# A change to a kernel

A Trainium2 kernel in Tile for eight cores. Each change is traced through the code before it is run; then its result is given, and at the end why.

## The inputs

From the reference program:

~~~python
kernel_name = 'mk_decoder_preln_d1_seqx_r4_672255'
~~~

The reference program's inputs, by name, type and shape, before any split over the cores:

~~~text
x: bfloat16 [32, 112, 256]
ctx_1024: bfloat16 [32, 375, 256]
L0_attn_W_qkv: bfloat16 [256, 768]
L0_attn_W_out: bfloat16 [256, 256]
L0_xattn_Wq: bfloat16 [256, 256]
L0_xattn_Wkv: bfloat16 [256, 512]
L0_xattn_Wo: bfloat16 [256, 256]
L0_xattn_rel_bias: bfloat16 [32, 16]
L0_ffn_router_w: bfloat16 [8, 256]
L0_ffn_gate_w: bfloat16 [8, 256, 512]
L0_ffn_gate_b: bfloat16 [8, 512]
L0_ffn_up_w: bfloat16 [8, 256, 512]
L0_ffn_up_b: bfloat16 [8, 512]
L0_ffn_down_w: bfloat16 [8, 512, 256]
L0_ffn_down_b: bfloat16 [8, 256]
~~~

## The kernel

This version passes the check below.

~~~python
import numpy as np
import ml_dtypes
import concourse.bass as bass
from concourse import mybir
BF = mybir.dt.bfloat16
F32 = mybir.dt.float32
AF = mybir.ActivationFunctionType
OP = mybir.AluOpType
AX = mybir.AxisListType
PSUM = bass.MemoryType.PSUM
B, S, D, KC, H = 4, 112, 256, 375, 16
T = B * S
CH = [(0, 128), (128, 128), (256, 119)]
RUNS = [[15, 0], [14, 21], [13, 48], [12, 66], [11, 80], [10, 89], [9, 96], [8, 100], [7, 104], [6, 105], [5, 106],
        [4, 107], [3, 108], [2, 109], [1, 110], [0, 111], [17, 112], [18, 113], [19, 114], [20, 115], [21, 116],
        [22, 117], [23, 118], [24, 119], [25, 123], [26, 127], [27, 134], [28, 143], [29, 157], [30, 175], [31, 202]]
NF = 512
NWARM = 8
RC_LO, RC_HI = 1e-25, 1e20
MULC = (0, 1, 2)
ORDER = [8 * g + 2 * r + p for r in range(4) for g in range(2) for p in range(2)]
def input_shard_spec():
    sh = (("core_a", "core_b", "hbm"), None, None)
    return {"x": sh, "ctx_1024": sh}
def _table(parts):
    off, o = {}, 0
    for n, a in parts.items():
        off[n] = (o, a.shape[1])
        o += a.shape[1]
    return np.concatenate(list(parts.values()), 1).astype(ml_dtypes.bfloat16), off
def _consts():
    c = {}
    c["ident"] = np.eye(128, dtype=np.float32)
    j = np.zeros((128, 112), np.float32)
    j[np.arange(112), 111 - np.arange(112)] = 1
    c["rev"] = j
    k = np.arange(128)[:, None]
    q = np.arange(112)[None, :]
    c["cmask"] = np.where((k <= q) & (k > q - 64), 0.0, -1e30).astype(np.float32)
    d = {}
    oh = np.zeros((32, NF), np.float32)
    for n, (bk, i0) in enumerate(RUNS):
        i1 = RUNS[n + 1][1] if n + 1 < len(RUNS) else NF
        oh[bk, i0:i1] = 1
    d["oh"] = oh
    return _table(c), _table(d)
def kernel(tc, ins, outs):
    nc = tc.nc
    (cb_np, off), (db_np, off2) = _consts()
    cdram = nc.inline_tensor(cb_np, name="cbtab")
    ddram = nc.inline_tensor(db_np, name="dbtab")
    fscr = [nc.dram_tensor(f"fscr{i}", [H, NF], BF) for i in range(2)]
    x, ctx = ins["x"], ins["ctx_1024"]
    V, A, G, PE = nc.vector, nc.scalar, nc.gpsimd, nc.tensor
    with tc.tile_pool(name="per", bufs=1) as per, tc.tile_pool(name="wk", bufs=3) as wk:
        x_sb = per.tile([S, B, D], BF, name="x_sb")
        nc.sync.dma_start(out=x_sb[:], in_=x.rearrange("b s d -> s b d"))
        relb = per.tile([32, H], BF, name="relb")
        nc.scalar.dma_start(out=relb[:], in_=ins["L0_xattn_rel_bias"][:, :])
        cb2 = per.tile([32, db_np.shape[1]], BF, name="cb2")
        nc.scalar.dma_start(out=cb2[:], in_=ddram[:, :])
        cb = per.tile([128, cb_np.shape[1]], BF, name="cb")
        nc.scalar.dma_start(out=cb[:], in_=cdram[:, :])
        wqkv = per.tile([128, 2, 768], BF, name="wqkv")
        nc.sync.dma_start(out=wqkv[:], in_=ins["L0_attn_W_qkv"].rearrange("(k p) n -> p k n", p=128))
        A.preload_act_table_set("natural_log_exp_and_others")
        ctx_sb = per.tile([128, 12, D], BF, name="ctx_sb")
        cf = ctx.rearrange("b k d -> (b k) d")
        nc.sync.dma_start(out=ctx_sb[:, 0:4, :], in_=cf[0:512, :].rearrange("(c p) d -> p c d", p=128))
        wkv = per.tile([128, 2, 512], BF, name="wkv")
        nc.sync.dma_start(out=wkv[:], in_=ins["L0_xattn_Wkv"].rearrange("(k p) n -> p k n", p=128))
        w256 = {}
        for n in ["L0_xattn_Wq", "L0_attn_W_out", "L0_xattn_Wo"]:
            w256[n] = per.tile([128, 2, 256], BF, name=n)
            nc.sync.dma_start(out=w256[n][:], in_=ins[n].rearrange("(k p) n -> p k n", p=128))
        nc.sync.dma_start(out=ctx_sb[:, 4:8, :], in_=cf[512:1024, :].rearrange("(c p) d -> p c d", p=128))
        nc.sync.dma_start(out=ctx_sb[:, 8:11, :], in_=cf[1024:1408, :].rearrange("(c p) d -> p c d", p=128))
        nc.sync.dma_start(out=ctx_sb[:92, 11, :], in_=cf[1408:1500, :])
        rw = per.tile([8, D], BF, name="rw")
        nc.sync.dma_start(out=rw[:], in_=ins["L0_ffn_router_w"][:, :])
        gbr = per.tile([64, 128], BF, name="gbr")
        nc.sync.dma_start(out=gbr[:32, :], in_=ins["L0_ffn_gate_b"].rearrange("e (c p) -> (e c) p", p=128))
        nc.sync.dma_start(out=gbr[32:, :], in_=ins["L0_ffn_up_b"].rearrange("e (c p) -> (e c) p", p=128))
        db = per.tile([8, D], BF, name="db")
        nc.sync.dma_start(out=db[:], in_=ins["L0_ffn_down_b"][:, :])
        wg = per.tile([128, 8, 2, 512], BF, name="wg")
        wu = per.tile([128, 8, 2, 512], BF, name="wu")
        wd = per.tile([128, 8, 4, 256], BF, name="wd")
        def C(n, p=128):
            o, w = off[n]
            return cb[:p, o:o + w]
        def C2(n, p=32):
            o, w = off2[n]
            return cb2[:p, o:o + w]
        ident, rev, cm0 = C("ident"), C("rev", 112), C("cmask", S)
        warm = per.tile([128, 512], BF, name="warm")
        V.memset(warm[:], 0.0)
        rcall = per.tile([S, 8, H], F32, name="rcall")
        ones = per.tile([S, S], BF, name="ones")
        G.memset(ones[:], 1.0)
        ysb = {0: per.tile([S, 2 * D + 16], BF, name="y0"), 2: per.tile([S, 2 * D], BF, name="y2")}
        every = {0: per.tile([S, 8, 2 * D + 16], BF, name="every0"), 2: per.tile([S, 8, 2 * D], BF, name="every2")}
        G.memset(ysb[0][:, 2 * D:], 0.0)
        eps = per.tile([128, 1], F32, name="eps")
        V.memset(eps[:], 1e-5)
        identf = per.tile([112, 112], F32, name="identf")
        va = per.tile([S, B, H, 17], BF, name="va")
        vx = per.tile([128, B, 3, H, 17], BF, name="vx")
        ctxT = per.tile([128, 2, 1536], BF, name="ctxT")
        kxT = per.tile([128, 2, 1536], BF, name="kxT")
        G.memset(va[:, :, :, 16:17], 1.0)
        G.memset(vx[:, :, :, :, 16:17], 1.0)
        G.memset(ctxT[:, :, 1500:], 0.0)
        NP = 5
        Pbuf = [per.tile([128, H * S + 16], BF, name=f"P{i}") for i in range(NP)]
        for p in Pbuf:
            G.memset(p[:, H * S:], 0.0)
        pcount = [0]
        EBm = per.tile([128, 3, H, S], BF, name="EBm")
        x2 = per.tile([S, B, D], F32, name="x2")
        x3 = per.tile([S, B, D], F32, name="x3")
        wqm = per.tile([128, 2, 2, 256], BF, name="wqm")
        wxm = per.tile([128, 2, 2, 256], BF, name="wxm")
        G.memset(wqm[:], 0.0)
        G.memset(wxm[:], 0.0)
        q2 = per.tile([128, 2, B, 2, S], BF, name="q2")
        kT = per.tile([128, 2, T], BF, name="kT")
        xnT = per.tile([128, 2, T], BF, name="xnT")
        xn3T = per.tile([128, 2, T], BF, name="xn3T")
        rwT = per.tile([128, 2, 8], F32, name="rwT")
        gub = per.tile([128, 64], F32, name="gub")
        gates = per.tile([S, B, 8], F32, name="gates")
        gT = per.tile([8, B, 128], BF, name="gT")
        G.memset(gT[:], 0.0)
        def newton_rsqrt(dst, var, tag, n):
            vv = wk.tile([S, n], F32, name="nv" + tag)
            t1 = wk.tile([S, n], F32, name="nt" + tag)
            I32 = mybir.dt.int32
            V.tensor_scalar(out=vv[:], in0=var, scalar1=1e-5, scalar2=None, op0=OP.add)
            V.tensor_scalar(out=t1[:].bitcast(I32), in0=vv[:].bitcast(I32), scalar1=1, scalar2=None, op0=OP.logical_shift_right)
            V.tensor_scalar(out=dst.bitcast(I32), in0=t1[:].bitcast(I32), scalar1=-1, scalar2=0x5F3759DF, op0=OP.mult, op1=OP.add)
            for _ in range(3):
                V.tensor_tensor(out=t1[:], in0=dst, in1=dst, op=OP.mult)
                V.scalar_tensor_tensor(out=t1[:], in0=t1[:], scalar=-0.5, in1=vv[:], op0=OP.mult, op1=OP.mult)
                V.scalar_tensor_tensor(out=dst, in0=t1[:], scalar=1.5, in1=dst, op0=OP.add, op1=OP.mult)
        E = mybir.EngineType
        from contextlib import ExitStack
        with ExitStack() as es:
            pM = es.enter_context(tc.tile_pool(name="pM", bufs=2, space=PSUM))
            pO = es.enter_context(tc.tile_pool(name="pO", bufs=2, space=PSUM))
            es2 = ExitStack()
            pS = es2.enter_context(tc.tile_pool(name="pS", bufs=2, space=PSUM))
            def misc(shape, dt):
                return pM.tile(shape, dt, name="misc")
            evi = [0]
            def evac(out, in_, eng=None):
                if eng is None:
                    eng = "AV"[evi[0] % 2]
                    evi[0] += 1
                (A.copy if eng == "A" else V.tensor_copy)(out=out, in_=in_)
            for i in range(2 * NWARM):
                wt = pS.tile([128, 2, 512], F32, name="Sp")
                wr = warm[:] if i < NWARM else x_sb[:, 0:2].rearrange("p b d -> p (b d)")
                PE.matmul(wt[:, 0, :], lhsT=wr[:, 0:128], rhs=wr, start=True, stop=True)
            relp = per.tile([32, 4, 2, 2], BF, name="relp")
            V.tensor_copy(out=relp[:], in_=relb[:].rearrange("b (g r p) -> b r g p", g=2, r=4, p=2))
            ft = misc([H, NF], F32)
            PE.matmul(ft[:], lhsT=relp[:].rearrange("b r g p -> b (r g p)"), rhs=C2("oh"), start=True, stop=True)
            fsb = per.tile([H, 2, NF], BF, name="fsb")
            A.copy(out=fsb[:, 0], in_=ft[:])
            A.activation(out=fsb[:, 1], in_=ft[:], func=AF.Exp)
            for i in range(2):
                nc.sync.dma_start(out=fscr[i][:, :], in_=fsb[:, i])
            for c, (o, n) in enumerate(CH):
                nc.sync.dma_start(out=EBm[:n, c], in_=bass.AP(tensor=fscr[int(c in MULC)], offset=o, ap=[[1, n], [NF, H], [1, S]]))
            for e in range(8):
                nc.sync.dma_start(out=wg[:, e], in_=ins["L0_ffn_gate_w"][e].rearrange("(k p) f -> p k f", p=128))
                nc.sync.dma_start(out=wu[:, e], in_=ins["L0_ffn_up_w"][e].rearrange("(k p) f -> p k f", p=128))
                nc.sync.dma_start(out=wd[:, e], in_=ins["L0_ffn_down_w"][e].rearrange("(k p) f -> p k f", p=128))
            st1 = per.tile([S, B, 6], F32, name="st1")
            mv1 = per.tile([S, B, 2], F32, name="mv1")
            rs1 = per.tile([S, B], F32, name="rs1")
            for b in range(B):
                V.bn_stats(out=st1[:, b], in_=x_sb[:, b])
            for b in range(B):
                V.bn_aggr(out=mv1[:, b], in_=st1[:, b])
            A.activation(out=rs1[:], in_=mv1[:, :, 1], func=AF.Ln, bias=eps[:S, :], scale=1.0)
            A.activation(out=rs1[:], in_=rs1[:], func=AF.Exp, scale=-0.5)
            xn1 = per.tile([S, B, D], BF, name="xn1")
            for bb in range(2):
                tp = misc([128, 2, 2, S], BF)
                for i in range(2):
                    b = 2 * bb + i
                    xn = xn1[:, b]
                    V.tensor_scalar(out=xn, in0=x_sb[:, b], scalar1=mv1[:, b, 0:1], scalar2=rs1[:, b:b + 1], op0=OP.subtract, op1=OP.mult)
                    for k in range(2):
                        PE.transpose(tp[:, k, i, :], xn[:, 128 * k:128 * k + 128], ident[:S, :S])
                evac(xnT[:, :, 2 * bb * S:2 * (bb + 1) * S], tp[:].rearrange("p k i s -> p k (i s)"))
            for k in range(2):
                for par in range(2):
                    eng = V if k == 0 else G
                    eng.tensor_copy(out=wqm[:, par, k].rearrange("p (h j d) -> p h j d", j=2, d=16)[:, :, par],
                                    in_=wqkv[:, k, 0:256].rearrange("p (h j d) -> p h j d", j=2, d=16)[:, :, par])
                    G.tensor_copy(out=wxm[:, par, k].rearrange("p (h j d) -> p h j d", j=2, d=16)[:, :, par],
                                  in_=w256["L0_xattn_Wq"][:, k].rearrange("p (h j d) -> p h j d", j=2, d=16)[:, :, par])
            def qkv_q(g, par):
                ps = (pO.tile([128, 512], F32, name="O") if par else misc([128, 512], F32))
                for k in range(2):
                    PE.matmul(ps[:, :T], lhsT=wqm[:, par, k, 128 * g:128 * g + 128], rhs=xnT[:, k, :], start=k == 0, stop=k == 1)
                evac(q2[:, g, :, par, :], ps[:, :T].rearrange("p (b s) -> p b s", b=B))
            def qkv_k(g):
                ps = misc([128, 512], F32)
                for k in range(2):
                    PE.matmul(ps[:, :T], lhsT=wqkv[:, k, 256 + 128 * g:384 + 128 * g], rhs=xnT[:, k, :], start=k == 0, stop=k == 1)
                evac(kT[:, g, :], ps[:, :T])
            def qkv_v(bb):
                ps = misc([S, 2, D], F32)
                for i in range(2):
                    b = 2 * bb + i
                    for k in range(2):
                        PE.matmul(ps[:, i], lhsT=xnT[:, k, b * S:(b + 1) * S], rhs=wqkv[:, k, 512:], start=k == 0, stop=k == 1)
                evac(va[:, 2 * bb:2 * bb + 2, :, 0:16], ps[:].rearrange("p i (h d) -> p i h d", h=H))
            for g in range(2):
                for par in range(2):
                    qkv_q(g, par)
                qkv_k(g)
            def ctx_tr(i4):
                tp = misc([128, 2, 4, 128], BF)
                for j in range(4):
                    i = 4 * i4 + j
                    n = 128 if i < 11 else 92
                    for k in range(2):
                        PE.transpose(tp[:, k, j, :n], ctx_sb[:n, i, 128 * k:128 * k + 128], ident[:n, :n])
                w = 512 if i4 < 2 else 476
                evac(ctxT[:, :, 512 * i4:512 * i4 + w], tp[:].rearrange("p k j s -> p k (j s)")[:, :, :w], "V")
            def ctx_k(i, g):
                o = 512 * i
                ps = misc([128, 512], F32)
                for k in range(2):
                    PE.matmul(ps[:], lhsT=wkv[:, k, 128 * g:128 * g + 128], rhs=ctxT[:, k, o:o + 512], start=k == 0, stop=k == 1)
                evac(kxT[:, g, o:o + 512], ps[:], "A")
            vxf = vx[:].rearrange("p b c h d -> p (b c) h d")
            def ctx_v(j):
                ps = misc([128, 2, D], F32)
                for ii in range(2):
                    b, c = divmod(2 * j + ii, 3)
                    o = b * KC + CH[c][0]
                    for k in range(2):
                        PE.matmul(ps[:, ii], lhsT=ctxT[:, k, o:o + 128], rhs=wkv[:, k, 256:], start=k == 0, stop=k == 1)
                evac(vxf[:, 2 * j:2 * j + 2, :, 0:16], ps[:].rearrange("p i (h d) -> p i h d", h=H), "A")
            def ctx_gen():
                for i in range(3):
                    ctx_tr(i)
                    yield
                    for g in range(2):
                        ctx_k(i, g)
                        yield
                    for j in ((0,), (1, 2), (3, 4, 5))[i]:
                        ctx_v(j)
                        yield
            def bias_gen():
                V.tensor_copy(out=identf[:], in_=ident[:112, :112])
                tb = misc([128, 2, 8], BF)
                for k in range(2):
                    PE.transpose(tb[:, k, :], rw[:, 128 * k:128 * k + 128], ident[:8, :8])
                V.tensor_copy(out=rwT[:], in_=tb[:])
                yield
                tb = misc([128, 64], BF)
                PE.transpose(tb[:], gbr[:], ident[:64, :64])
                V.tensor_copy(out=gub[:], in_=tb[:])
                yield
            def transp(src, dst, perm, eng):
                tp = misc([128, 2, S], BF)
                for k in range(2):
                    PE.transpose(tp[:, k, :], src[:, 128 * k:128 * k + 128], perm)
                evac(dst, tp[:], eng)
            def normalise(O, idx):
                On = wk.tile([S, D], BF, name="On")
                rc = rcall[:, idx]
                V.reciprocal(out=rc, in_=O[:S, :, 16])
                V.tensor_tensor(out=On[:].rearrange("p (h d) -> p h d", h=H), in0=O[:S, :, 0:16],
                                in1=rc.unsqueeze(2).to_broadcast([S, H, 16]), op=OP.mult)
                return On
            def outproj(OT, w, res, dst):
                ps = misc([S, D], F32)
                for k in range(2):
                    PE.matmul(ps[:], lhsT=OT[:, k, :], rhs=w256[w][:, k, :], start=k == 0, stop=k == 1)
                V.tensor_tensor(out=dst, in0=ps[:], in1=res, op=OP.add)
            def stats(src, tag):
                st = wk.tile([S, 6], F32, name="st" + tag)
                mv = wk.tile([S, 2], F32, name="mv" + tag)
                V.bn_stats(out=st[:], in_=src)
                V.bn_aggr(out=mv[:], in_=st[:])
                return mv
            qxs = [per.tile([128, 2, 2, S], BF, name=f"qx{b}") for b in range(B)]
            def chain_S(b, O, On=None):
                On = On or normalise(O, b)
                yield
                OT = wk.tile([128, 2, S], BF, name="OT")
                transp(On, OT[:], ident[:S, :S], "V")
                yield
                outproj(OT, "L0_attn_W_out", x_sb[:, b], x2[:, b])
                mv = stats(x2[:, b], "2")
                rs = wk.tile([S, 1], F32, name="rs2")
                A.activation(out=rs[:], in_=mv[:, 1:2], func=AF.Ln, bias=eps[:S, :], scale=1.0)
                A.activation(out=rs[:], in_=rs[:], func=AF.Exp, scale=-0.5)
                yield
                xn = wk.tile([S, D], BF, name="xn")
                V.tensor_scalar(out=xn[:], in0=x2[:, b], scalar1=mv[:, 0:1], scalar2=rs[:, 0:1], op0=OP.subtract, op1=OP.mult)
                yield
                xnT2 = wk.tile([128, 2, S], BF, name="xnT2")
                transp(xn, xnT2[:], rev, "V")
                yield
                ps = misc([128, 2, 2, S], F32)
                for g in range(2):
                    for par in range(2):
                        for k in range(2):
                            PE.matmul(ps[:, g, par], lhsT=wxm[:, par, k, 128 * g:128 * g + 128], rhs=xnT2[:, k, :], start=k == 0, stop=k == 1)
                evac(qxs[b][:], ps[:], "V")
                yield
            def chain_X(b, O, On=None):
                On = On or normalise(O, 4 + b)
                yield
                OT = wk.tile([128, 2, S], BF, name="OT")
                transp(On, OT[:], rev, "V")
                yield
                outproj(OT, "L0_xattn_Wo", x2[:, b], x3[:, b])
                mv = stats(x3[:, b], "3")
                yield
                rs = wk.tile([S, 1], F32, name="rs3")
                if b < 2:
                    A.activation(out=rs[:], in_=mv[:, 1:2], func=AF.Ln, bias=eps[:S, :], scale=1.0)
                    A.activation(out=rs[:], in_=rs[:], func=AF.Exp, scale=-0.5)
                else:
                    newton_rsqrt(rs[:], mv[:, 1:2], "3", 1)
                xf = wk.tile([S, D], F32, name="xf")
                V.tensor_scalar(out=xf[:], in0=x3[:, b], scalar1=mv[:, 0:1], scalar2=rs[:, 0:1], op0=OP.subtract, op1=OP.mult)
                yield
                tp = misc([128, 2, S], F32)
                for k in range(2):
                    PE.transpose(tp[:, k, :], xf[:, 128 * k:128 * k + 128], identf[:])
                xfT = wk.tile([128, 2, S], F32, name="xfT", bufs=4)
                evac(xfT[:], tp[:], "A")
                G.tensor_copy(out=xn3T[:, :, b * S:(b + 1) * S], in_=xfT[:])
                yield
                if b < 2 or not fast[0]:
                    yield from route(b, xfT)
                else:
                    routes.append(route(b, xfT))
            def route(b, xfT):
                lg = misc([S, 8], F32)
                for k in range(2):
                    PE.matmul(lg[:], lhsT=xfT[:, k, :], rhs=rwT[:, k, :], start=k == 0, stop=k == 1)
                m8 = wk.tile([S, 8], F32, name="m8")
                V.max(out=m8[:], in_=lg[:])
                lgs = wk.tile([S, 8], F32, name="lgs")
                V.tensor_scalar(out=lgs[:], in0=lg[:], scalar1=m8[:, 0:1], scalar2=None, op0=OP.subtract)
                mk = wk.tile([S, 8], F32, name="mk")
                V.tensor_scalar(out=mk[:], in0=lg[:], scalar1=m8[:, 1:2], scalar2=None, op0=OP.is_ge)
                ex = wk.tile([S, 8], F32, name="ex")
                zs = wk.tile([S, 1], F32, name="zs")
                if b < 2:
                    A.activation(out=ex[:], in_=lgs[:], func=AF.Exp, accum_out=zs[:])
                    yield
                else:
                    th = wk.tile([S, 8], F32, name="th")
                    dn = wk.tile([S, 8], F32, name="dn")
                    A.activation(out=th[:], in_=lgs[:], func=AF.Tanh, scale=0.5)
                    yield
                    V.tensor_scalar(out=dn[:], in0=th[:], scalar1=-1.0, scalar2=1.0, op0=OP.mult, op1=OP.add)
                    V.reciprocal(out=dn[:], in_=dn[:])
                    V.scalar_tensor_tensor(out=ex[:], in0=th[:], scalar=1.0, in1=dn[:], op0=OP.add, op1=OP.mult)
                    V.tensor_reduce(out=zs[:], in_=ex[:], axis=AX.X, op=OP.add)
                em = wk.tile([S, 8], F32, name="em")
                V.tensor_tensor(out=em[:], in0=mk[:], in1=ex[:], op=OP.mult)
                sm = wk.tile([S, 1], F32, name="sm")
                V.tensor_reduce(out=sm[:], in_=em[:], axis=AX.X, op=OP.add)
                V.scalar_tensor_tensor(out=sm[:], in0=zs[:], scalar=1e-9, in1=sm[:], op0=OP.mult, op1=OP.add)
                V.reciprocal(out=sm[:], in_=sm[:])
                V.tensor_scalar(out=gates[:, b], in0=em[:], scalar1=sm[:, 0:1], scalar2=None, op0=OP.mult)
                yield
                gp = misc([8, S], F32)
                PE.transpose(gp[:], gates[:, b], identf[:])
                V.tensor_copy(out=gT[:, b, :S], in_=gp[:])
                yield
            units = [("S", b, 0) for b in range(B)] + [("X", b, c) for b in range(B) for c in range(3)]
            Ps, Os, Sps = {}, {}, {}
            def score(hs):
                kind, b, c = units[hs // 2]
                t = hs % 2
                Sp = pS.tile([128, 2, 512], F32, name="Sp")
                Sps[hs] = Sp
                n = S if kind == "S" else CH[c][1]
                addb = kind == "S" or c not in MULC
                if addb:
                    for rr in range(2):
                        bb = cm0.unsqueeze(1).to_broadcast([S, 4, S]) if kind == "S" else EBm[:n, c, 8 * t + 4 * rr:8 * t + 4 * rr + 4]
                        PE.matmul(Sp[:, rr, :448].rearrange("p (h s) -> p h s", h=4), lhsT=ident[:n, :], rhs=bb, start=True, stop=False, skip_group_check=True)
                for g in range(2):
                    for rr in range(2):
                        r = 2 * t + rr
                        if kind == "S":
                            kk = kT[32 * r:32 * r + 32, g, b * S:(b + 1) * S]
                            qq = q2[32 * r:32 * r + 32, g, b]
                        else:
                            o = b * KC + CH[c][0]
                            kk = kxT[32 * r:32 * r + 32, g, o:o + n]
                            qq = qxs[b][32 * r:32 * r + 32, g]
                        PE.matmul(Sp[:n, rr, 224 * g:224 * g + 224], lhsT=kk, rhs=qq.rearrange("p j s -> p (j s)"),
                                  start=not addb, stop=True, skip_group_check=True)
            def expo(hs):
                kind, b, c = units[hs // 2]
                t = hs % 2
                n = S if kind == "S" else CH[c][1]
                if t == 0:
                    Ps[hs // 2] = Pbuf[pcount[0] % NP]
                    pcount[0] += 1
                P = Ps[hs // 2]
                A.activation(out=P[:n, t * 896:(t + 1) * 896].rearrange("p (a c) -> p a c", a=2),
                             in_=Sps[hs][:n, :, :448], func=AF.Exp, scale=0.25 if kind == "S" else 1.0)
            def mult(hs):
                kind, b, c = units[hs // 2]
                if kind == "S" or c not in MULC:
                    return
                t = hs % 2
                n = CH[c][1]
                P = Ps[hs // 2]
                (G if c == 0 else V).tensor_tensor(out=P[:n, t * 896:(t + 1) * 896].rearrange("p (h s) -> p h s", h=8),
                                                       in0=P[:n, t * 896:(t + 1) * 896].rearrange("p (h s) -> p h s", h=8),
                                                       in1=EBm[:n, c, 8 * t:8 * t + 8], op=OP.mult)
            avn = {}
            def av(hs):
                kind, b, c = units[hs // 2]
                t = hs % 2
                key = (kind, b)
                if key not in Os:
                    Os[key] = pO.tile([128, H, 17], F32, name="O")
                    avn[key] = 0
                tot = 2 if kind == "S" else 6
                O, P = Os[key], Ps[hs // 2]
                n = S if kind == "S" else CH[c][1]
                for pos in range(8 * t, 8 * t + 8):
                    h = ORDER[pos]
                    vv = va[:, b, h, :] if kind == "S" else vx[:n, b, c, h, :]
                    PE.matmul(O[:, h, :], lhsT=P[:n, pos * S:pos * S + 128], rhs=vv, start=avn[key] == 0 and pos == 8 * t,
                              stop=avn[key] == tot - 1, skip_group_check=True)
                avn[key] += 1
                if avn[key] == tot:
                    chains.append(chain_S(b, O) if kind == "S" else chain_X(b, O))
                    owner[id(chains[-1])] = key
            chains, owner, routes, fast = [], {}, [], [True]
            done = set()
            def advance(lst, k=99):
                for gen in list(lst)[:k]:
                    try:
                        next(gen)
                    except StopIteration:
                        lst.remove(gen)
                        done.add(owner.get(id(gen)))
            bg = [bias_gen()]
            qkv_v(0)
            cx = [ctx_gen()]
            vdone = [False]
            pend_mult, pend_av = [], []
            NH = 2 * len(units)
            score(0)
            hs = 0
            step = 0
            scored = 1
            while hs < NH or pend_av or pend_mult:
                assert step < 200
                advance(chains)
                while scored <= hs + 1 and scored < NH:
                    kind, b, c = units[scored // 2]
                    if not (kind == "S" or ("S", b) in done):
                        break
                    score(scored)
                    scored += 1
                did = None
                if hs < scored and hs < NH:
                    expo(hs)
                    did = hs
                    hs += 1
                for h2 in pend_mult:
                    mult(h2)
                    k2 = units[h2 // 2]
                    pend_av.append((step + (4 if k2[0] == "X" and k2[2] == 0 else 1), h2))
                pend_mult = [did] if did is not None else []
                for it in [p for p in pend_av if p[0] <= step]:
                    pend_av.remove(it)
                    av(it[1])
                if step == 0:
                    qkv_v(1)
                else:
                    advance(cx, 1)
                    advance(bg, 1)
                step += 1
            xchains = list(chains)
            es2.close()
            pG = es.enter_context(tc.tile_pool(name="pG", bufs=4, space=PSUM))
            def moe_group(b0, nb, side):
                t0, n = b0 * S, nb * S
                acc = wk.tile([S, 2, D], F32, name="acc", bufs=2)
                hbuf = {}
                def down(e):
                    h = hbuf.pop(e)
                    if e == 0:
                        Z = pO.tile([128, 2, D], F32, name="O")
                        for i in range(nb):
                            PE.matmul(Z[:, i, :], lhsT=gT[:, b0 + i, :], rhs=db[:], start=i == 0, stop=True, skip_group_check=True)
                        V.tensor_tensor(out=acc[:], in0=Z[:S], in1=x3[:, b0:b0 + nb], op=OP.add)
                    Y = pO.tile([128, 2, D], F32, name="O")
                    for i in range(nb):
                        for f in range(4):
                            PE.matmul(Y[:, i, :], lhsT=h[:, f, i * S:i * S + 128], rhs=wd[:, e, f, :], start=i == 0 and f == 0,
                                      stop=f == 3, skip_group_check=True)
                        dst = ysb[b0][:, i * D:(i + 1) * D] if e == 7 else acc[:, i]
                        V.scalar_tensor_tensor(out=dst, in0=Y[:S, i, :], scalar=gates[:, b0 + i, e:e + 1], in1=acc[:, i], op0=OP.mult, op1=OP.add)
                for e in range(8):
                    h = wk.tile([128, 4, 224 + 16], BF, name="h", bufs=3)
                    sl = wk.tile([128, 4, n], BF, name="sl", bufs=2)
                    G.memset(h[:, :, n:n + 16], 0.0)
                    for f in range(4):
                        gu = pG.tile([128, 2, 256], F32, name="gu")
                        for j, w in enumerate((wg, wu)):
                            for k in range(2):
                                PE.matmul(gu[:, j, :n], lhsT=w[:, e, k, 128 * f:128 * f + 128], rhs=xn3T[:, k, t0:t0 + n],
                                          start=k == 0, stop=k == 1)
                        A.activation(out=sl[:, f, :], in_=gu[:, 0, :n], func=AF.Silu, bias=gub[:, 4 * e + f:4 * e + f + 1])
                        V.scalar_tensor_tensor(out=h[:, f, :n], in0=gu[:, 1, :n], scalar=gub[:, 32 + 4 * e + f:33 + 4 * e + f],
                                               in1=sl[:, f, :], op0=OP.add, op1=OP.mult)
                        if f % 2 == 0:
                            continue
                        advance(side)
                    hbuf[e] = h
                    if e:
                        down(e - 1)
                down(7)
                if fast[0] and b0 == 0:
                    while side:
                        advance(side)
                    flag()
                send(b0, nb)
            def flag():
                ok = wk.tile([S, 8, H], F32, name="ok")
                okr = wk.tile([S, 1], F32, name="okr")
                okb = wk.tile([S, 1], BF, name="okb")
                V.tensor_scalar(out=ok[:], in0=rcall[:], scalar1=RC_LO, scalar2=None, op0=OP.is_ge)
                V.scalar_tensor_tensor(out=ok[:], in0=rcall[:], scalar=RC_HI, in1=ok[:], op0=OP.is_le, op1=OP.mult)
                V.tensor_reduce(out=okr[:], in_=ok[:], axis=AX.XY, op=OP.min)
                V.tensor_copy(out=okb[:], in_=okr[:])
                rk = wk.tile([32, H], F32, name="rk")
                rkr = wk.tile([32, 1], F32, name="rkr")
                rkb = wk.tile([32, 1], BF, name="rkb")
                V.tensor_scalar(out=rk[:], in0=relb[:], scalar1=-20.0, scalar2=None, op0=OP.is_ge)
                V.scalar_tensor_tensor(out=rk[:], in0=relb[:], scalar=20.0, in1=rk[:], op0=OP.is_le, op1=OP.mult)
                V.tensor_reduce(out=rkr[:], in_=rk[:], axis=AX.X, op=OP.min)
                V.tensor_copy(out=rkb[:], in_=rkr[:])
                ps = misc([S, 1], F32)
                PE.matmul(ps[:], lhsT=ones[:], rhs=okb[:], start=True, stop=False)
                PE.matmul(ps[:], lhsT=ones[:32, :], rhs=rkb[:], start=False, stop=True)
                V.tensor_scalar(out=ysb[0][:, 2 * D:2 * D + 1], in0=ps[:], scalar1=S + 32 - 0.5, scalar2=None, op0=OP.is_lt)
            o = outs[0].rearrange("(r b) s d -> s r b d", r=8)
            def send(b0, nb):
                ev, y_sb = every[b0], ysb[b0]
                with tc.collective(replica_groups=[list(range(8))], shared_outs=[ev[:]], sems=1) as cc:
                    (recv,) = cc.sems
                    cc.remote_dma_broadcast_einops(ev[:], y_sb[:], remote_sem=recv, repeat="R p f -> S p R f")
                    cc.wait_inc(recv, 16, acquire=[ev[:]])
                for i in range(nb):
                    (nc.scalar if i and b0 else nc.sync).dma_start(out=o[:, :, b0 + i, :], in_=ev[:, :, i * D:(i + 1) * D])
            def moe_pass(side):
                moe_group(0, 2, side)
                while side:
                    advance(side)
                moe_group(2, 2, [])
            while xchains:
                advance(xchains)
            moe_pass(routes)
            fast[0] = False
            fl = per.tile([1, 1], F32, name="fl")
            fli = per.tile([1, 1], mybir.dt.int32, name="fli")
            V.tensor_reduce(out=fl[:], in_=every[0][0:1, :, 2 * D:2 * D + 1], axis=AX.XY, op=OP.max)
            V.tensor_copy(out=fli[:], in_=fl[:])
            bad = nc.values_load(fli[0:1, 0:1], min_val=0, max_val=1,
                                 skip_runtime_bounds_check_because="a maximum of 0/1 flags; selects a branch only")
        with tc.If(bad > 0), tc.tile_pool(name="sf", bufs=1) as sf, ExitStack() as es:
            pM = es.enter_context(tc.tile_pool(name="pM2", bufs=2, space=PSUM))
            pO = es.enter_context(tc.tile_pool(name="pO2", bufs=2, space=PSUM))
            pG = es.enter_context(tc.tile_pool(name="pG2", bufs=4, space=PSUM))
            def safe_attn(kind, b):
                O = pO.tile([128, H, 17], F32, name="O")
                On = wk.tile([S, D], BF, name="On")
                sm = wk.tile([S, H], F32, name="sfsm")
                scale, n = (0.25, S) if kind == "S" else (1.0, KC)
                chunks = [(0, S)] if kind == "S" else CH
                for pos, h in enumerate(ORDER):
                    g, r, p = h // 8, (h % 8) // 2, h % 2
                    rows = slice(32 * r, 32 * r + 32)
                    ps = misc([S, 512], F32)
                    if kind == "X" and pos % 8 == 0:
                        BQ = sf.tile([S, 8, KC], BF, name="BQ")
                        nc.sync.dma_start(out=BQ[:], in_=bass.AP(tensor=fscr[0], offset=pos * NF, ap=[[1, S], [NF, 8], [1, KC]]))
                    if kind == "S":
                        PE.matmul(ps[:, :n], lhsT=cm0, rhs=ident[:S, :S], start=True, stop=False, skip_group_check=True)
                        PE.matmul(ps[:, :n], lhsT=q2[rows, g, b, p, :], rhs=kT[rows, g, b * S:b * S + n], start=False, stop=True, skip_group_check=True)
                    else:
                        PE.matmul(ps[:, :n], lhsT=ident[:S, :S], rhs=BQ[:, pos % 8, :], start=True, stop=False, skip_group_check=True)
                        PE.matmul(ps[:, :n], lhsT=qxs[b][rows, g, p, :], rhs=kxT[rows, g, b * KC:b * KC + n], start=False, stop=True, skip_group_check=True)
                    mx = wk.tile([S, 1], F32, name="sfmx")
                    V.tensor_reduce(out=mx[:], in_=ps[:, :n], axis=AX.X, op=OP.max)
                    V.tensor_scalar(out=mx[:], in0=mx[:], scalar1=-scale, scalar2=None, op0=OP.mult)
                    Pq = sf.tile([S, KC], BF, name="Pq")
                    A.activation(out=Pq[:, :n], in_=ps[:, :n], func=AF.Exp, scale=scale, bias=mx[:, 0:1], accum_out=sm[:, h:h + 1])
                    for ci, (o0, w) in enumerate(chunks):
                        tp = misc([128, S], BF)
                        PE.transpose(tp[:w, :], Pq[:, o0:o0 + w], ident[:S, :S])
                        PT = wk.tile([128, S], BF, name="sfPT")
                        V.tensor_copy(out=PT[:w, :], in_=tp[:w, :])
                        vv = va[:, b, h, 0:16] if kind == "S" else vx[:w, b, ci, h, 0:16]
                        PE.matmul(O[:S, h, 0:16], lhsT=PT[:w, :], rhs=vv, start=pos == 0 and ci == 0, stop=ci == len(chunks) - 1, skip_group_check=True)
                rc = wk.tile([S, H], F32, name="sfrc")
                V.reciprocal(out=rc[:], in_=sm[:])
                V.tensor_tensor(out=On[:].rearrange("p (h d) -> p h d", h=H), in0=O[:S, :, 0:16],
                                in1=rc[:].unsqueeze(2).to_broadcast([S, H, 16]), op=OP.mult)
                return On
            for b in range(B):
                for _ in chain_S(b, None, safe_attn("S", b)):
                    pass
                for _ in chain_X(b, None, safe_attn("X", b)):
                    pass
            moe_pass([])
~~~

## The check

Each version is built for the chip and then run in the instruction-level simulator with its race detector on. The run must end, and the outputs must be finite and agree with the reference within bounds. A version can fail by a data race, a semaphore race, a deadlock, NaN or inf, wrong values, a read of memory that it has not written, or a refusal by the build. The simulator fills memory that was never written with NaN and refuses most reads of bytes that still belong to an earlier tile. Tile gives a tile its slot at its first write; tiles of one tag take their slots in the order in which the code first writes them, while other ready work may be reordered; a deadlock over slots is found when the kernel is built.

## Change 1, to the kernel above

~~~diff
--- before.py
+++ after.py
@@ -16,6 +16,7 @@
         [22, 117], [23, 118], [24, 119], [25, 123], [26, 127], [27, 134], [28, 143], [29, 157], [30, 175], [31, 202]]
 NF = 512
 NWARM = 8
+CAP = 96
 RC_LO, RC_HI = 1e-25, 1e20
 MULC = (0, 1, 2)
 ORDER = [8 * g + 2 * r + p for r in range(4) for g in range(2) for p in range(2)]
@@ -37,6 +38,10 @@
     k = np.arange(128)[:, None]
     q = np.arange(112)[None, :]
     c["cmask"] = np.where((k <= q) & (k > q - 64), 0.0, -1e30).astype(np.float32)
+    c["iota"] = np.tile(np.arange(1, CAP + 1, dtype=np.float32), (128, 1))
+    lt = np.zeros((128, 112), np.float32)
+    lt[:112] = np.arange(112)[:, None] < np.arange(112)[None, :]
+    c["lt"] = lt
     d = {}
     oh = np.zeros((32, NF), np.float32)
     for n, (bk, i0) in enumerate(RUNS):
@@ -101,6 +106,7 @@
         ysb = {0: per.tile([S, 2 * D + 16], BF, name="y0"), 2: per.tile([S, 2 * D], BF, name="y2")}
         every = {0: per.tile([S, 8, 2 * D + 16], BF, name="every0"), 2: per.tile([S, 8, 2 * D], BF, name="every2")}
         G.memset(ysb[0][:, 2 * D:], 0.0)
+        G.memset(every[2][:, 3, 256:272], 0.0)
         eps = per.tile([128, 1], F32, name="eps")
         V.memset(eps[:], 1e-5)
         identf = per.tile([112, 112], F32, name="identf")
@@ -130,19 +136,16 @@
         rwT = per.tile([128, 2, 8], F32, name="rwT")
         gub = per.tile([128, 64], F32, name="gub")
         gates = per.tile([S, B, 8], F32, name="gates")
+        mkall = per.tile([S, B, 8], BF, name="mkall")
+        p1all = per.tile([S, B, 8], BF, name="p1all")
+        xnb = per.tile([S, B, D], BF, name="xnb")
         gT = per.tile([8, B, 128], BF, name="gT")
         G.memset(gT[:], 0.0)
-        def newton_rsqrt(dst, var, tag, n):
-            vv = wk.tile([S, n], F32, name="nv" + tag)
-            t1 = wk.tile([S, n], F32, name="nt" + tag)
-            I32 = mybir.dt.int32
-            V.tensor_scalar(out=vv[:], in0=var, scalar1=1e-5, scalar2=None, op0=OP.add)
-            V.tensor_scalar(out=t1[:].bitcast(I32), in0=vv[:].bitcast(I32), scalar1=1, scalar2=None, op0=OP.logical_shift_right)
-            V.tensor_scalar(out=dst.bitcast(I32), in0=t1[:].bitcast(I32), scalar1=-1, scalar2=0x5F3759DF, op0=OP.mult, op1=OP.add)
-            for _ in range(3):
-                V.tensor_tensor(out=t1[:], in0=dst, in1=dst, op=OP.mult)
-                V.scalar_tensor_tensor(out=t1[:], in0=t1[:], scalar=-0.5, in1=vv[:], op0=OP.mult, op1=OP.mult)
-                V.scalar_tensor_tensor(out=dst, in0=t1[:], scalar=1.5, in1=dst, op0=OP.add, op1=OP.mult)
+        mhalf = per.tile([S, 1], F32, name="mhalf")
+        G.memset(mhalf[:], -0.5)
+        def pool_rsqrt(dst, var):
+            G.tensor_scalar(out=dst, in0=var, scalar1=1e-5, scalar2=None, op0=OP.add)
+            G.tensor_tensor(out=dst, in0=dst, in1=mhalf[:], op=OP.pow)
         E = mybir.EngineType
         from contextlib import ExitStack
         with ExitStack() as es:
@@ -332,7 +335,7 @@
                     A.activation(out=rs[:], in_=mv[:, 1:2], func=AF.Ln, bias=eps[:S, :], scale=1.0)
                     A.activation(out=rs[:], in_=rs[:], func=AF.Exp, scale=-0.5)
                 else:
-                    newton_rsqrt(rs[:], mv[:, 1:2], "3", 1)
+                    pool_rsqrt(rs[:], mv[:, 1:2])
                 xf = wk.tile([S, D], F32, name="xf")
                 V.tensor_scalar(out=xf[:], in0=x3[:, b], scalar1=mv[:, 0:1], scalar2=rs[:, 0:1], op0=OP.subtract, op1=OP.mult)
                 yield
@@ -342,11 +345,15 @@
                 xfT = wk.tile([128, 2, S], F32, name="xfT", bufs=4)
                 evac(xfT[:], tp[:], "A")
                 G.tensor_copy(out=xn3T[:, :, b * S:(b + 1) * S], in_=xfT[:])
+                G.tensor_copy(out=xnb[:, b], in_=xf[:])
                 yield
                 if b < 2 or not fast[0]:
                     yield from route(b, xfT)
                 else:
                     routes.append(route(b, xfT))
+            ohflat = ctx_sb[:].rearrange("p c d -> p (c d)")
+            def ohv(j):
+                return ohflat[:S, j * 16 * CAP:(j + 1) * 16 * CAP].rearrange("p (i e c) -> p i e c", i=2, e=8)
             def route(b, xfT):
                 lg = misc([S, 8], F32)
                 for k in range(2):
@@ -355,8 +362,16 @@
                 V.max(out=m8[:], in_=lg[:])
                 lgs = wk.tile([S, 8], F32, name="lgs")
                 V.tensor_scalar(out=lgs[:], in0=lg[:], scalar1=m8[:, 0:1], scalar2=None, op0=OP.subtract)
-                mk = wk.tile([S, 8], F32, name="mk")
-                V.tensor_scalar(out=mk[:], in0=lg[:], scalar1=m8[:, 1:2], scalar2=None, op0=OP.is_ge)
+                mk = mkall[:, b]
+                V.tensor_scalar(out=mk, in0=lg[:], scalar1=m8[:, 1:2], scalar2=None, op0=OP.is_ge)
+                if fast[0]:
+                    cp = misc([S, 8], F32)
+                    PE.matmul(cp[:], lhsT=C("lt", S), rhs=mk, start=True, stop=b % 2 == 0)
+                    if b % 2:
+                        PE.matmul(cp[:], lhsT=ones[:], rhs=mkall[:, b - 1], start=False, stop=True)
+                    V.scalar_tensor_tensor(out=p1all[:, b], in0=cp[:], scalar=1.0, in1=mk, op0=OP.add, op1=OP.mult)
+                    V.tensor_tensor(out=ohv(0)[:, b % 2], in0=C("iota", S).unsqueeze(1).to_broadcast([S, 8, CAP]),
+                                    in1=p1all[:, b].unsqueeze(2).to_broadcast([S, 8, CAP]), op=OP.is_equal)
                 ex = wk.tile([S, 8], F32, name="ex")
                 zs = wk.tile([S, 1], F32, name="zs")
                 if b < 2:
@@ -372,12 +387,15 @@
                     V.scalar_tensor_tensor(out=ex[:], in0=th[:], scalar=1.0, in1=dn[:], op0=OP.add, op1=OP.mult)
                     V.tensor_reduce(out=zs[:], in_=ex[:], axis=AX.X, op=OP.add)
                 em = wk.tile([S, 8], F32, name="em")
-                V.tensor_tensor(out=em[:], in0=mk[:], in1=ex[:], op=OP.mult)
+                V.tensor_tensor(out=em[:], in0=mk, in1=ex[:], op=OP.mult)
                 sm = wk.tile([S, 1], F32, name="sm")
                 V.tensor_reduce(out=sm[:], in_=em[:], axis=AX.X, op=OP.add)
                 V.scalar_tensor_tensor(out=sm[:], in0=zs[:], scalar=1e-9, in1=sm[:], op0=OP.mult, op1=OP.add)
                 V.reciprocal(out=sm[:], in_=sm[:])
                 V.tensor_scalar(out=gates[:, b], in0=em[:], scalar1=sm[:, 0:1], scalar2=None, op0=OP.mult)
+                if fast[0]:
+                    G.tensor_tensor(out=ohv(1)[:, b % 2], in0=ohv(0)[:, b % 2],
+                                    in1=gates[:, b].unsqueeze(2).to_broadcast([S, 8, CAP]), op=OP.mult)
                 yield
                 gp = misc([8, S], F32)
                 PE.transpose(gp[:], gates[:, b], identf[:])
@@ -498,9 +516,79 @@
             xchains = list(chains)
             es2.close()
             pG = es.enter_context(tc.tile_pool(name="pG", bufs=4, space=PSUM))
+            def moe_sparse(hf, side):
+                b0 = 2 * hf
+                oh, gg = ohv(0), ohv(1)
+                xg = ctxT[:, hf, 0:8 * CAP * 2].rearrange("p (k c) -> p k c", k=2)
+                oT = every[2][:].rearrange("p r f -> p (r f)") if hf == 0 else Pbuf[3][:]
+                half = 4 * CAP
+                for j in range(2):
+                    for k in range(2):
+                        xp = misc([128, half], F32)
+                        for i in range(2):
+                            PE.matmul(xp[:], lhsT=xnb[:, b0 + i, 128 * k:128 * k + 128],
+                                      rhs=oh[:, i, 4 * j:4 * j + 4].rearrange("p e c -> p (e c)"), start=i == 0, stop=i == 1)
+                        evac(xg[:, k, j * half:(j + 1) * half], xp[:])
+                Y = pO.tile([128, 2, D], F32, name="O")
+                def otrans(q):
+                    tp = misc([CAP, 4, 2, S], BF)
+                    for e4 in range(4):
+                        for i in range(2):
+                            PE.transpose(tp[:, e4, i, :], gg[:, i, 4 * q + e4, :], ident[:S, :S])
+                    evac(oT[:CAP, q * 8 * S:(q + 1) * 8 * S], tp[:].rearrange("p e i s -> p (e i s)"))
+                def scatter(p, eo):
+                    for i in range(2):
+                        for e2 in range(2):
+                            e = 2 * p + e2
+                            PE.matmul(Y[:, i, :], lhsT=oT[:CAP, (2 * e + i) * S:(2 * e + i) * S + 128], rhs=eo[:CAP, e2, :],
+                                      start=p == 0 and i == 0 and e2 == 0, stop=False, skip_group_check=True)
+                def down(p, hs2):
+                    ep = pO.tile([128, 2, D], F32, name="O")
+                    for e2 in range(2):
+                        e = 2 * p + e2
+                        for f in range(4):
+                            PE.matmul(ep[:, e2, :], lhsT=hs2[e2][:, f * CAP:f * CAP + 128], rhs=wd[:, e, f, :],
+                                      start=e2 == 0 and f == 0, stop=f == 3, skip_group_check=True)
+                    eo = wk.tile([128, 2, D], BF, name="eo", bufs=2)
+                    evac(eo[:CAP], ep[:CAP], "A" if p % 2 else "V")
+                    return eo
+                otrans(0)
+                otrans(1)
+                hp, pe = [], None
+                for e in range(8):
+                    h = wk.tile([128, 4 * CAP + 32], BF, name="hsp", bufs=4)
+                    sl = wk.tile([128, 4, CAP], BF, name="slsp")
+                    G.memset(h[:, 4 * CAP:], 0.0)
+                    for f in range(4):
+                        gu = pG.tile([128, 2, 256], F32, name="gu")
+                        for j, w in enumerate((wg, wu)):
+                            for k in range(2):
+                                PE.matmul(gu[:, j, :CAP], lhsT=w[:, e, k, 128 * f:128 * f + 128], rhs=xg[:, k, e * CAP:(e + 1) * CAP],
+                                          start=k == 0, stop=k == 1)
+                        A.activation(out=sl[:, f, :], in_=gu[:, 0, :CAP], func=AF.Silu, bias=gub[:, 4 * e + f:4 * e + f + 1])
+                        V.scalar_tensor_tensor(out=h[:, f * CAP:(f + 1) * CAP], in0=gu[:, 1, :CAP],
+                                               scalar=gub[:, 32 + 4 * e + f:33 + 4 * e + f], in1=sl[:, f, :], op0=OP.add, op1=OP.mult)
+                    advance(side)
+                    hp.append(h)
+                    if e % 2 == 0 and e:
+                        eo = down(e // 2 - 1, hp[e - 2:e])
+                        if pe is not None:
+                            scatter(*pe)
+                        pe = (e // 2 - 1, eo)
+                eo = down(3, hp[6:8])
+                scatter(*pe)
+                while hf == 0 and side:
+                    advance(side)
+                for i in range(2):
+                    PE.matmul(Y[:, i, :], lhsT=gT[:, b0 + i, :], rhs=db[:], start=False, stop=False, skip_group_check=True)
+                scatter(3, eo)
+                V.tensor_tensor(out=ysb[b0][:, 0:2 * D].rearrange("p (b d) -> p b d", b=2), in0=Y[:S], in1=x3[:, b0:b0 + 2], op=OP.add)
+                if hf == 0:
+                    flag()
+                send(b0, 2)
             def moe_group(b0, nb, side):
                 t0, n = b0 * S, nb * S
-                acc = wk.tile([S, 2, D], F32, name="acc", bufs=2)
+                acc = wk.tile([S, 2, D], F32, name="acc", bufs=1)
                 hbuf = {}
                 def down(e):
                     h = hbuf.pop(e)
@@ -517,8 +605,8 @@
                         dst = ysb[b0][:, i * D:(i + 1) * D] if e == 7 else acc[:, i]
                         V.scalar_tensor_tensor(out=dst, in0=Y[:S, i, :], scalar=gates[:, b0 + i, e:e + 1], in1=acc[:, i], op0=OP.mult, op1=OP.add)
                 for e in range(8):
-                    h = wk.tile([128, 4, 224 + 16], BF, name="h", bufs=3)
-                    sl = wk.tile([128, 4, n], BF, name="sl", bufs=2)
+                    h = wk.tile([128, 4, 224 + 16], BF, name="h", bufs=1)
+                    sl = wk.tile([128, 4, n], BF, name="sl", bufs=1)
                     G.memset(h[:, :, n:n + 16], 0.0)
                     for f in range(4):
                         gu = pG.tile([128, 2, 256], F32, name="gu")
@@ -536,10 +624,6 @@
                     if e:
                         down(e - 1)
                 down(7)
-                if fast[0] and b0 == 0:
-                    while side:
-                        advance(side)
-                    flag()
                 send(b0, nb)
             def flag():
                 ok = wk.tile([S, 8, H], F32, name="ok")
@@ -548,7 +632,8 @@
                 V.tensor_scalar(out=ok[:], in0=rcall[:], scalar1=RC_LO, scalar2=None, op0=OP.is_ge)
                 V.scalar_tensor_tensor(out=ok[:], in0=rcall[:], scalar=RC_HI, in1=ok[:], op0=OP.is_le, op1=OP.mult)
                 V.tensor_reduce(out=okr[:], in_=ok[:], axis=AX.XY, op=OP.min)
-                V.tensor_copy(out=okb[:], in_=okr[:])
+                V.tensor_reduce(out=okb[:], in_=p1all[:], axis=AX.XY, op=OP.max)
+                V.scalar_tensor_tensor(out=okb[:], in0=okb[:], scalar=float(CAP), in1=okr[:], op0=OP.is_le, op1=OP.mult)
                 rk = wk.tile([32, H], F32, name="rk")
                 rkr = wk.tile([32, 1], F32, name="rkr")
                 rkb = wk.tile([32, 1], BF, name="rkb")
@@ -570,6 +655,10 @@
                 for i in range(nb):
                     (nc.scalar if i and b0 else nc.sync).dma_start(out=o[:, :, b0 + i, :], in_=ev[:, :, i * D:(i + 1) * D])
             def moe_pass(side):
+                if fast[0]:
+                    moe_sparse(0, side)
+                    moe_sparse(1, [])
+                    return
                 moe_group(0, 2, side)
                 while side:
                     advance(side)
@@ -599,8 +688,8 @@
                     rows = slice(32 * r, 32 * r + 32)
                     ps = misc([S, 512], F32)
                     if kind == "X" and pos % 8 == 0:
-                        BQ = sf.tile([S, 8, KC], BF, name="BQ")
-                        nc.sync.dma_start(out=BQ[:], in_=bass.AP(tensor=fscr[0], offset=pos * NF, ap=[[1, S], [NF, 8], [1, KC]]))
+                        BQ = ohflat[:S, 0:8 * KC].rearrange("p (h k) -> p h k", h=8)
+                        nc.sync.dma_start(out=BQ, in_=bass.AP(tensor=fscr[0], offset=pos * NF, ap=[[1, S], [NF, 8], [1, KC]]))
                     if kind == "S":
                         PE.matmul(ps[:, :n], lhsT=cm0, rhs=ident[:S, :S], start=True, stop=False, skip_group_check=True)
                         PE.matmul(ps[:, :n], lhsT=q2[rows, g, b, p, :], rhs=kT[rows, g, b * S:b * S + n], start=False, stop=True, skip_group_check=True)
~~~

### Trace

1. The diff in order, no judgement.
- `CAP = 96`; table `cb` gains `iota` (96 columns) and `lt` (112 columns).
- `G.memset(every[2][:, 3, 256:272], 0.0)`.
- New `per` tiles `mkall`, `p1all`, `xnb`, `mhalf`; `newton_rsqrt` becomes `pool_rsqrt`.
- `chain_X` fills `xnb` on Pool.
- `ohv(j)` views `ctx_sb` as one-hot storage; `route` adds a `cp` tile (tag `misc`), `p1all`, `ohv(0)` and `ohv(1)`.
- New `moe_sparse`: `misc`, `O`, `gu`, `hsp`, `slsp`, `eo`; it reuses `ctxT`, `every[2]` and `Pbuf[3]`.
- `moe_group`: `acc`, `h`, `sl` at one buffer; its flag call goes.
- `flag` folds in the capacity test; `moe_pass` takes the sparse path when fast; `BQ` moves into `ctx_sb`.

2. Tables. `iota` reaches 96, exact in bf16. `lt[k, q] = k < q` is used as `lhsT`, so output row q counts earlier rows: an exclusive prefix. `C` picks both up through `off`. Both are loaded by the one DMA of `cb`.

3. Pool rsqrt. `G.tensor_scalar` adds 1e-5 and `G.tensor_tensor(... op=OP.pow)` raises to `mhalf` = -0.5. All operands are SBUF fp32 `[112,1]`, so the ban on Pool touching PSUM is kept. The variance is non-negative, so the base is positive. The Trainium skill does not say whether Pool takes `pow`; a small build risk remains.

4. Does `ohv` overwrite context still needed? The flat row is 12*256 = 3072 elements; `ohv(0)` is 0:1536 and `ohv(1)` 1536:3072, each 2*8*96. The last reader, `ctx_tr(2)`, is generator item 10, traced at step 10. X batch 0 expands half-steps 8 to 13 and its chain needs several more steps before `route(0)`, so the transposes precede in code and the tile dependency orders the write after them. For b = 2, 3 the routes run from `advance(side)` inside the expert loop of half 0. By then the gather matmuls on `oh` and both `otrans` calls on `gg` are traced. Closed.

5. Route counts. For b = 1: `cp = lt.T@mk1 + ones.T@mkall[:, 0]`, started then stopped. `mkall[:, 0]` exists, since chain 0 routes first; for b = 3, `route(2)` is advanced ahead of `route(3)`. `p1all = (cp+1)*mk` is at most 224, exact in bf16, with one PSUM input only. `lg` and `cp` fit two `misc` slots, as `lg`'s readers are all traced before `cp`. The yields still match up.

6. Gather. `xp` is 384 fp32 = 1536 bytes, one bank. `xg` is `ctxT[:, hf, 0:1536]` seen as `[128, 2, 768]`; the columns for e = 7 are 672:768. `ctxT`'s readers `ctx_k` and `ctx_v` finish being traced around step 15. `xnb[:, 0:2]` is written in `chain_X` before `route`. Every column of `xp` is written; slots with no token give zeros, which stay finite.

7. Is the 128-wide read of `oT` covered? `otrans(0)` writes 0:896 and `otrans(1)` 896:1792. The last scatter, e = 7, i = 1, reads 1680:1808. In `every[2]` flat column 1792 is r = 3, f = 256, and 256:272 is memset; `Pbuf[3]` has 1808 columns with 1792: zeroed. The transpose output is 1792 bytes in one bank, with 112-element, 4-byte-aligned runs. Fully covered.

8. Expert tiles. `hsp` has 416 columns: f = 3 reads 288:416, with 384:416 memset. Runs f = 0..2 spill into the next f's columns, yielding rows 96..127 of `ep`, which `ep[:CAP]` ignores. At e = 4, h2, h3, h4 are live and h0, h1 released by `down(0)`: four slots suffice.

9. Do the two `O` slots lock with the long-lived `Y`? `Y` takes its slot at its first write in `scatter(0)` at e = 4, after ep0 and ep1 were first written. ep0 is in A, ep1 in B; `Y` takes A once ep0 is evacuated, and ep2, ep3 reuse B. `Y` waits on no later tile of the tag. No cycle.

10. `Y`'s bits. The first scatter has `start=True` into `Y[:, 0]`, with M = 128, clearing the whole bank's bits on four quadrants. `Y[:, 1]` then overwrites and everything later adds. No matmul sets stop; by the Trainium skill's PSUM page `last_mm` has no observable effect, and `skip_group_check=True` is on each. The sum is every expert's scatter, plus `gT` with `db`, plus `x3`. That is the same sum as the dense form.

11. Can a peer's broadcast land in `every[2]` while this core's scatter of half 0 still reads it? `send(2)` names `shared_outs=[ev[:]]`, and a Tile collective carries ready signals for which its peers wait. The memset, `otrans` and scatter accesses are on the same tile before that collective, so the ready signal has them as predecessors. The safe path already sends into `every[0]` after local reads, which needs the same handshake. The hazard closes on that signal, whose body is not printed.

12. `flag` runs after `while hf == 0 and side`, so all four `p1all` slices exist. The bf16 max is exact and accumulates nothing; `okb <= 96` times `okr` gives 0/1. Overflow gives a sum below 144 minus a half, and the maximum over cores sends all cores to the dense path. Dropped tokens thus cannot survive.

13. `h` at one buffer: h(1)'s memset needs `down(0)`, traced later. Does that lock? The PE work of `down(0)` needs h(0), `wd` and two `O` slots; the four `gu` tiles of e = 1 fit pG. In a middle trip, Vector's earlier work frees Y before it meets the next h. `sl` and `acc` also advance.

14. Space. Gains are about 10.3 KB (`eo` 2048, `hsp` 3328, `slsp` 2304, `xnb` 2048, tables 416, small ones). Savings in `wk` are about 7.7 KB, and `BQ` leaves 6000 bytes in `sf`. The peak, with `sf` open, falls. `BQ` in `ctx_sb` uses 3000 of 3072 columns, written by DMA before its matmuls.

15. Weighing. No step ended in a fault. The riskiest access is `every[2]` used as scratch while peers will write it; `shared_outs=[ev[:]]` with its ready signal closes it. Smaller doubts are Pool `pow`, the bf16 `tensor_reduce` max output, and bf16 rounding of gates and `eo`. A pass is the forecast.

Verdict before the run: it passes the check (chance of passing: 77 in 100).

### Result

The version passed the check.

## Why change 1 passed

A near version read memory that it had not written, or went out of bounds:

~~~text
concourse.bass_interp.WorkerFailure: Worker process crashed during simulation: 1 (exit code 1), 2 (exit code 1), 3 (exit code 1), 4 (exit code 1), 5 (exit code 1), 6 (exit code 1), 7 (exit code 1), 8 (exit code 1)
Worker 1 raised RuntimeError: Attempt to read data for sbuf tensor every2_142 (id: 28) accessed memory that's partially uninitialized
(The other workers' errors are in this exception's `raised`, and on stderr.)
~~~

From that version to this one:

~~~diff
--- before.py
+++ after.py
@@ -107,4 +107,5 @@
         every = {0: per.tile([S, 8, 2 * D + 16], BF, name="every0"), 2: per.tile([S, 8, 2 * D], BF, name="every2")}
         G.memset(ysb[0][:, 2 * D:], 0.0)
+        G.memset(every[2][:, 3, 256:272], 0.0)
         eps = per.tile([128, 1], F32, name="eps")
         V.memset(eps[:], 1e-5)
@@ -552,4 +553,6 @@
                     evac(eo[:CAP], ep[:CAP], "A" if p % 2 else "V")
                     return eo
+                otrans(0)
+                otrans(1)
                 hp, pe = [], None
                 for e in range(8):
@@ -567,6 +570,4 @@
                                                scalar=gub[:, 32 + 4 * e + f:33 + 4 * e + f], in1=sl[:, f, :], op0=OP.add, op1=OP.mult)
                     advance(side)
-                    if e in (0, 2):
-                        otrans(e // 2)
                     hp.append(h)
                     if e % 2 == 0 and e:
~~~

The easiest place to break is `scatter`, which reads 128 columns from blocks 112 wide. `otrans` writes columns 0:1792 of `oT`. The last read, e = 7, i = 1, takes 1680:1808. For half 0 `oT` is `every[2]` flattened, where column 1792 is r = 3, f = 256; `G.memset(every[2][:, 3, 256:272], 0.0)` covers 1792:1808.

The near version lacks that line, and its message names `every2` as "partially uninitialized". It names no instruction, but before `send(2)` only `scatter` reads `every[2]`, and its e = 7, i = 1 matmul is the only one that goes past column 1792. Both `otrans` calls of the near version also precede the first `scatter`, traced at e = 4, so of the differing lines only the memset bears on this message. The deciding rule is the checker's: a matmul may not read memory never written. The 16 extra columns feed only rows 112 to 127 of `Y`, which `in0=Y[:S]` drops. `Pbuf[3]`, used for half 1, has its tail zeroed by the old loop over `Pbuf`.

The other differing lines guard a second place. In the near version `otrans(1)` stood at e = 2, after `advance(side)`. By the advance at e = 1, `route` for b = 2 and b = 3 has rewritten `ohv(1)`, so experts 4 to 7 of half 0 would have scattered with the wrong batches' gates. Here `otrans(0)` and `otrans(1)` come before the loop. That fault alone: not run.

The trace in hindsight. Step 7 decided it: it recounted 1680:1808 against 1792 and named the memset that closes it. Step 4 closed the other risk by noting that both `otrans` calls are traced before the routes of b = 2 and 3 advance. Step 11 rested on the collective's ready signal, whose code is not printed. The pass settles, for the builder and simulator, Pool `pow`, the bf16 `tensor_reduce` max and the accuracy of the bf16 gates and `eo`; a chip run of these is not run.

To carry over. When a scratch view is packed with narrow blocks but read at a fixed 128 columns, check that the last block's overhang is written. When a shared view is refilled by interleaved generators, check that its last reader is traced before the generator advance that refills it.
